# Compressed interaction network over embedding fields with a dense top tower

A Trainium2 kernel in raw Bass, and a series of changes to it. Each change is traced through the code, then its result is given.

The batch runs as eight tiles of 128 rows, each cut into four "pairs" of four embedding dimensions, so 32 pairs pass through a software pipeline spread over five engines. The Pool queue gathers embedding rows, the scalar engine copies them into `rows4`, the PE transposes them into `turned`, and `x4` holds the result with fields on partitions in two slots. The sync engine stores each `x4` slot to the DRAM buffer `wheel` and reads it back as rotated copies in `rot` for layer 1 and as broadcast fields in `xb` for layers 2 and 3. The vector and Pool engines form the products, the PE contracts them with the layer weights in PSUM, and ReLU results are summed over dimensions and fed to a three-layer tower. Every hand-over is ordered by an explicit semaphore count, with a hand-unrolled prologue for the first pairs, and pair 0 gets its rotations on chip without going through `wheel`.

## The inputs

The reference program's inputs, by name, type and shape:

~~~text
dense_ctx: float32 [1024, 16]
ids: int32 [1024, 32]
tbl_0: float32 [1250, 16]
tbl_1: float32 [1000, 16]
tbl_2: float32 [1000, 16]
tbl_3: float32 [12500, 16]
tbl_4: float32 [12500, 16]
tbl_5: float32 [1250, 16]
tbl_6: float32 [1000, 16]
tbl_7: float32 [12500, 16]
tbl_8: float32 [12500, 16]
tbl_9: float32 [1250, 16]
tbl_10: float32 [125000, 16]
tbl_11: float32 [1000, 16]
tbl_12: float32 [1250, 16]
tbl_13: float32 [125000, 16]
tbl_14: float32 [1250, 16]
tbl_15: float32 [125000, 16]
tbl_16: float32 [1250, 16]
tbl_17: float32 [125000, 16]
tbl_18: float32 [125000, 16]
tbl_19: float32 [125000, 16]
tbl_20: float32 [1000, 16]
tbl_21: float32 [1000, 16]
tbl_22: float32 [12500, 16]
tbl_23: float32 [1000, 16]
tbl_24: float32 [1250, 16]
tbl_25: float32 [1250, 16]
tbl_26: float32 [1000, 16]
tbl_27: float32 [12500, 16]
tbl_28: float32 [1000, 16]
tbl_29: float32 [1000, 16]
tbl_30: float32 [125000, 16]
tbl_31: float32 [1250, 16]
W_top1: float32 [208, 512]
b_top1: float32 [512]
W_top2: float32 [512, 256]
b_top2: float32 [256]
W_top3: float32 [256, 1]
L0_rec_W0: float32 [32, 32, 64]
L0_rec_W1: float32 [32, 64, 64]
L0_rec_W2: float32 [32, 64, 64]
~~~

## The kernel

This version passes the check below.

~~~python
from contextlib import ExitStack
import numpy as np
import concourse.bass as bass
from concourse import mybir
F32 = mybir.dt.float32
I32 = mybir.dt.int32
ALU = mybir.AluOpType
ACT = mybir.ActivationFunctionType
SUMS = 5
BATCH, FIELDS, DIM, HID = 1024, 32, 16, 64
P128 = 128
QUAD = 32
TILES = BATCH // P128
DPP = 4
PPT = DIM // DPP
PAIRS = TILES * PPT
COLS = DPP * P128
CHUNK = COLS // 2
ROT = P128 // FIELDS
L1_FULL = FIELDS // 2 // ROT
L1_TILES = L1_FULL + 1
WHEEL = FIELDS + FIELDS // 2
DVE_PAIRS = 3
MT = FIELDS // 4
GROUP = 4
GROUPS = 2 * MT // GROUP
TPC = FIELDS // PPT
TOP1, TOP2 = 512, 256
M1, M2 = TOP1 // P128, TOP2 // P128
HALF = BATCH // 2
def build_program(nc, dense_t, ids, tables, w0_fwd, w0_bwd, w1_cin, w2_cin,
                  w_top1, b_top1, w_top2, b_top2, w_top3, y_out):
    ctx = ExitStack()
    with ctx:
        def sb(name, shape, dt=F32):
            return ctx.enter_context(nc.sbuf_tensor(name, shape, dt))
        def pb(name, shape):
            return ctx.enter_context(nc.psum_tensor(name, shape, F32))
        def sem(name):
            return ctx.enter_context(nc.semaphore(name))
        ids_sb = sb("ids_sb", [P128, FIELDS], I32)
        rows = sb("rows", [P128, FIELDS, DIM])
        rows4 = sb("rows4", [P128, DIM, 4, FIELDS])
        ident = sb("ident", [P128, P128])
        x4 = sb("x4", [P128, 2, COLS])
        rot = sb("rot", [P128, 2, L1_TILES, COLS])
        z1 = sb("z1", [P128, 2, L1_TILES, COLS])
        xb = sb("xb", [P128, PPT, MT, COLS])
        z = sb("z", [P128, 2, 2, GROUP, COLS])
        r12 = sb("r12", [P128, PPT, COLS])
        r3 = sb("r3", [HID, PPT, COLS])
        r = [r12[0:HID, :, :], r12[HID:P128, :, :], r3[:, :, :]]
        zacc = [sb("zacc12", [P128, COLS]), sb("zacc3", [HID, COLS])]
        zsum = [sb("zsum12", [P128, BATCH]), sb("zsum3d", [HID + DIM, BATCH])]
        w0_sb = sb("w0_sb", [P128, L1_TILES, HID])
        w0b_sb = sb("w0b_sb", [P128, L1_FULL, HID])
        w1_sb = sb("w1_sb", [P128, 2 * MT, HID])
        w2_sb = sb("w2_sb", [P128, 2 * MT, HID])
        wt1_sb = sb("wt1_sb", [P128, 2, TOP1])
        wt2_sb = sb("wt2_sb", [P128, M1, TOP2])
        wt3_sb = sb("wt3_sb", [P128, M2])
        bt1_sb = sb("bt1_sb", [P128, M1])
        bt2_sb = sb("bt2_sb", [P128, M2])
        rot0_rows = z[:, 1, :, :, :].rearrange("p s g n -> p (s g n)")[:, 0:DPP * FIELDS * (FIELDS // 2 + 1)]\
            .rearrange("p (d w) -> p d w", d=DPP)
        h1 = xb[:, 0, :, :].rearrange("p (h m) n -> p h m n", h=2)
        h2 = xb[:, 1, 0:2 * M2, :].rearrange("p (h m) n -> p h m n", h=2)
        y_sb = xb[0:1, 2, 0:2, :].rearrange("p h n -> p (h n)")
        wheel = nc.dram_tensor("wheel", (PPT, WHEEL, COLS), F32, kind="Internal").ap()
        xk = [pb(f"xk{n}", [P128, 2, COLS]) for n in (2, 3)]
        acc1 = pb("acc_l1", [P128, COLS])
        acc = [pb(f"acc_l23_{n}", [P128, COLS]) for n in range(2)]
        turned = pb("turned", [P128, COLS])
        rot0_ps = [xk[0][:, 0, :], xk[0][:, 1, :], xk[1][:, 0, :], xk[1][:, 1, :], acc[0][0:FIELDS, :]]
        h1_ps = [xk[0][:, 0, :], xk[0][:, 1, :], xk[1][:, 0, :], xk[1][:, 1, :]]
        h2_ps = [acc[0][:, :], acc[1][:, :]]
        y_ps = [turned[0:1, :], acc1[QUAD:QUAD + 1, :]]
        ids_loaded = [sem(f"ids_loaded{c}") for c in range(PPT)]
        gathered = [sem(f"gathered{c}") for c in range(PPT)]
        gather_let_go = sem("gather_let_go")
        ident_zero, ident_ready = sem("ident_zero"), sem("ident_ready")
        cin_w_loaded = [sem("w0_loaded"), sem("w1_loaded"), sem("w2_loaded")]
        w0_ready = sem("w0_ready")
        tower_loaded = sem("tower_loaded")
        rows_spread = sem("rows_spread")
        pair_turned = sem("pair_turned")
        rot0_spread = sem("rot0_spread")
        rot0_turned = sem("rot0_turned")
        x4_ready = sem("x4_ready")
        wheel_stored = [sem(f"wheel_stored{s}") for s in range(2)]
        rot_loaded = [sem(f"rot_loaded{s}") for s in range(2)]
        xb_loaded = [sem(f"xb_loaded{s}") for s in range(PPT)]
        z1_ready = sem("z1_ready")
        l1_done = sem("l1_done")
        z_ready = [sem("z2_ready"), sem("z3_ready")]
        z_used = [sem("z2_used"), sem("z3_used")]
        r_ready = [sem(f"r{n}_ready") for n in (1, 2, 3)]
        xk_ready = [sem("xk2_ready"), sem("xk3_ready")]
        summed = [sem("summed12"), sem("summed3")]
        h1_done, h1_ready = sem("h1_done"), sem("h1_ready")
        h2_done, h2_ready = sem("h2_done"), sem("h2_ready")
        y_done, y_ready, y_stored = sem("y_done"), sem("y_ready"), sem("y_stored")
        def wait(eng, s, value):
            if not isinstance(value, int) or value > 0:
                eng.wait_ge(s, value)
        def in_range(t):
            return not isinstance(t, int) or 0 <= t < PAIRS
        def alone(p):
            return in_range(p - 3) != in_range(p - 5)
        def steps(eng, step, last, first=0, peeled=2):
            for tile in range(first, peeled):
                for j in range(PPT):
                    step(tile, j)
            with eng.Fori(peeled, last + 1) as tile:
                for j in range(PPT):
                    step(tile, j)
            for tile in range(last + 1, TILES + 2):
                for j in range(PPT):
                    step(tile, j)
        block = ctx.enter_context(nc.Block())
        @block.sync
        def _(sp):
            def load_ids(tile, c):
                sp.dma_start(ids_sb[:, TPC * c:TPC * (c + 1)],
                             ids[bass.ts(tile, P128), TPC * c:TPC * (c + 1)]).then_inc(ids_loaded[c], 16)
            for c in range(PPT):
                load_ids(0, c)
            sp.dma_start(w0_sb[:, 0:L1_FULL, :], w0_fwd[:, 0:L1_FULL, :]).then_inc(cin_w_loaded[0], 16)
            sp.dma_start(w0_sb[0:FIELDS, L1_FULL, :], w0_fwd[0:FIELDS, L1_FULL, :]).then_inc(cin_w_loaded[0], 16)
            sp.dma_start(w0b_sb[:, :, :], w0_bwd).then_inc(cin_w_loaded[0], 16)
            sp.dma_start(w1_sb[:, :, :], w1_cin).then_inc(cin_w_loaded[1], 16)
            sp.dma_start(w2_sb[:, :, :], w2_cin).then_inc(cin_w_loaded[2], 16)
            for dst, src in ((wt1_sb[:, 0, :], w_top1[0:P128, :]), (wt1_sb[0:HID + DIM, 1, :], w_top1[P128:, :]),
                             (wt2_sb[:, :, :], w_top2), (wt3_sb[:, :], w_top3), (bt1_sb[:, :], b_top1),
                             (bt2_sb[:, :], b_top2), (zsum[1][HID:HID + DIM, :], dense_t)):
                sp.dma_start(dst, src).then_inc(tower_loaded, 16)
            def spread_fields(t, jj):
                wait(sp, z_ready[1], GROUPS * (t - 4) + GROUPS)
                for q in range(4):
                    src = wheel[jj, q:, :]
                    src = bass.AP(src.tensor, src.offset, [[0, QUAD], [4 * COLS, MT], [1, COLS]])
                    sp.dma_start(xb[QUAD * q:QUAD * (q + 1), jj, :, :], src).then_inc(xb_loaded[jj], 16)
            def step(tile, j):
                t = PPT * tile + j
                slot = j % 2
                if in_range(t - 2) and not (isinstance(t, int) and t < PPT + 2):
                    spread_fields(t - 2, (j - 2) % PPT)
                if in_range(t):
                    sp.wait_ge(x4_ready, t + 1)
                    sp.dma_start(wheel[j], x4[0:WHEEL, slot, :]).then_inc(wheel_stored[slot], 16)
                    sp.wait_ge(wheel_stored[slot], 16 * (2 * tile + j // 2 + 1))
                    for g in range(ROT if not isinstance(t, int) or t > 0 else 0):
                        tiles = L1_TILES if g == 0 else L1_FULL
                        src = wheel[j, g:, :]
                        src = bass.AP(src.tensor, src.offset, [[COLS, FIELDS], [ROT * COLS, tiles], [1, COLS]])
                        sp.dma_start(rot[FIELDS * g:FIELDS * (g + 1), slot, 0:tiles, :], src)\
                            .then_inc(rot_loaded[slot], 16)
                if isinstance(t, int) and t < PPT:
                    spread_fields(t, j)
                c = (j + 2) % PPT
                nxt = tile + (1 if j < 2 else 2)
                if not isinstance(nxt, int) or nxt < TILES:
                    sp.wait_ge(gathered[c], 16 * TPC * nxt)
                    load_ids(nxt, c)
            for c in range(2):
                sp.wait_ge(gathered[c], 16 * TPC)
                load_ids(1, c)
            steps(sp, step, TILES - 3)
            sp.wait_ge(y_ready, 2)
            sp.dma_start(y_out, y_sb).then_inc(y_stored, 16)
            sp.wait_ge(y_stored, 16)
        @block.gpsimd
        def _(pool):
            def gather(tile, c):
                pool.wait_ge(ids_loaded[c], 16 * (tile + 1))
                wait(pool, rows_spread, PPT * tile)
                pool.sem_inc(gather_let_go, 1)
                for n in range(TPC * c, TPC * (c + 1)):
                    pool.indirect_dma_start(
                        out=rows[:, n, :], out_offset=None, in_=tables[n],
                        in_offset=bass.IndirectOffsetOnAxis(ap=ids_sb[:, n:n + 1], axis=0),
                    ).then_inc(gathered[c], 16)
            def dim_sum(n, tile, jj):
                if jj == 0:
                    return
                t = PPT * tile + jj
                out, zs = (r12, zsum[0]) if n == 0 else (r3, zsum[1][0:HID, :])
                pool.wait_ge(r_ready[n + 1], t + 1)
                wait(pool, summed[n], SUMS * tile + jj - 1)
                first = out[:, 0, :] if jj == 1 else zacc[n][:, :]
                pool.tensor_tensor(zacc[n][:, :], first, out[:, jj, :], ALU.add).then_inc(summed[n], 1)
                if jj == PPT - 1:
                    pool.wait_ge(summed[n], SUMS * tile + 3)
                    pool.tensor_tensor(zacc[n][:, 0:CHUNK], zacc[n][:, 0:CHUNK], zacc[n][:, CHUNK:COLS], ALU.add)\
                        .then_inc(summed[n], 1)
                    pool.wait_ge(summed[n], SUMS * tile + 4)
                    pool.tensor_tensor(zs[:, bass.ts(tile, P128)], zacc[n][:, 0:P128], zacc[n][:, P128:CHUNK], ALU.add)\
                        .then_inc(summed[n], 1)
            pool.memset(ident[:, :], 0.0).then_inc(ident_zero, 1)
            pool.wait_ge(ident_zero, 1)
            pool.affine_select(out=ident[:, :], in_=ident[:, :], compare_op=ALU.not_equal, fill=1.0, base=0,
                               pattern=[[-1, P128]], channel_multiplier=1).then_inc(ident_ready, 1)
            for c in range(PPT):
                gather(0, c)
            def step(tile, j):
                t = PPT * tile + j - 1
                if in_range(t) and not (isinstance(t, int) and t < DVE_PAIRS):
                    slot = (j - 1) % 2
                    if isinstance(t, int) and t == DVE_PAIRS:
                        pool.wait_ge(z1_ready, 2 * DVE_PAIRS)
                    pool.wait_ge(rot_loaded[slot], 16 * ROT * (2 * tile + (j - 1) // 2 + slot))
                    pool.wait_ge(x4_ready, t + 1)
                    wait(pool, l1_done, t - 1)
                    pool.tensor_tensor(z1[:, slot, 0:L1_FULL, :],
                                       x4[:, slot, :].unsqueeze(1).broadcast_to([P128, L1_FULL, COLS]),
                                       rot[:, slot, 0:L1_FULL, :], ALU.mult).then_inc(z1_ready, 1)
                    pool.tensor_tensor(z1[0:FIELDS, slot, L1_FULL, :], x4[0:FIELDS, slot, :],
                                       rot[0:FIELDS, slot, L1_FULL, :], ALU.mult).then_inc(z1_ready, 1)
                if not isinstance(tile, int) or tile + 1 < TILES:
                    gather(tile + 1, j)
                for n in range(2):
                    lag = 4 + 2 * n
                    i, jj = tile + (j - lag) // PPT, (j - lag) % PPT
                    if not isinstance(i, int) or 0 <= i < TILES:
                        dim_sum(n, i, jj)
            steps(pool, step, TILES - 2)
        @block.scalar
        def _(act):
            def spread_rows(tile, pairs=range(PPT)):
                if pairs[0] == 0:
                    for c in range(PPT):
                        act.wait_ge(gathered[c], 16 * TPC * (tile + 1))
                    wait(act, pair_turned, PPT * tile)
                for jj in pairs:
                    dims = slice(DPP * jj, DPP * (jj + 1))
                    src = rows[:, :, dims].rearrange("p m d -> p d m").unsqueeze(2).broadcast_to([P128, DPP, 4, FIELDS])
                    nc.scalar.activation(rows4[:, dims, :, :], src, ACT.Copy).then_inc(rows_spread, 1)
            def relu(n, tile, jj, done, done_at, sums, halves):
                act.wait_ge(done, done_at)
                wait(act, summed[n // 2], SUMS * (tile - 1) + max(jj, 1))
                if halves:
                    for c in range(2):
                        last = nc.scalar.activation(r[n][:, jj, CHUNK * c:CHUNK * (c + 1)],
                                                    sums[HID * c:HID * (c + 1), 0:CHUNK], ACT.Relu)
                else:
                    side = HID * (n - 1)
                    last = nc.scalar.activation(r[n][:, jj, :], sums[side:side + HID, :], ACT.Relu)
                last.then_inc(r_ready[n], 1)
            def spread(n, t, jj, u):
                act.wait_ge(r_ready[n], t + 1)
                wait(act, z_ready[n], GROUPS * (t - 1) + GROUPS // 2 * (u + 1))
                if u == 0:
                    for q in (0, 2):
                        last = nc.scalar.activation(xk[n][QUAD * q:QUAD * (q + 2), 0, :], r[n][:, jj, :], ACT.Copy)
                else:
                    for q in range(4):
                        k0 = QUAD * ((q + 1) % 2)
                        last = nc.scalar.activation(xk[n][QUAD * q:QUAD * (q + 1), 1, :], r[n][k0:k0 + QUAD, jj, :],
                                                    ACT.Copy)
                last.then_inc(xk_ready[n], 1)
            def to_sbuf(p, tile, j):
                slot = j % 2
                act.wait_ge(pair_turned, p + 1)
                wait(act, z1_ready, 2 * (p - 2) + 2)
                wait(act, xb_loaded[j], 16 * 4 * tile)
                nc.scalar.activation(x4[:, slot, :], turned[:, :], ACT.Copy).then_inc(x4_ready, 1)
            nc.scalar.preload_act_table(ACT.Relu)
            def step(tile, j):
                p = PPT * tile + j
                t1, t2 = p - 2, p - 4
                if in_range(t1):
                    relu(0, tile + (j - 2) // PPT, (j - 2) % PPT, l1_done, t1 + 1, acc1, True)
                    if isinstance(t1, int) and t1 == 2:
                        spread_rows(1)
                    spread(0, t1, (j - 2) % PPT, 0)
                if in_range(t2):
                    spread(1, t2, j, 0)
                if in_range(p):
                    to_sbuf(p, tile, j)
                if in_range(t1):
                    spread(0, t1, (j - 2) % PPT, 1)
                if in_range(t2):
                    spread(1, t2, j, 1)
                if j == PPT - 1 and (not isinstance(tile, int) or tile + 1 < TILES):
                    spread_rows(tile + 1)
                t = p - 3
                if in_range(t):
                    relu(1, tile + (j - 3) // PPT, (j - 3) % PPT, z_used[0], GROUPS * (t + 1), acc[j % 2], alone(p))
                t = p - 5
                if in_range(t):
                    relu(2, tile + (j - 5) // PPT, (j - 5) % PPT, z_used[1], GROUPS * (t + 1), acc[j % 2], alone(p))
            spread_rows(0, range(2))
            to_sbuf(0, 0, 0)
            spread_rows(0, range(2, PPT))
            to_sbuf(1, 0, 1)
            act.wait_ge(wheel_stored[0], 16)
            to_sbuf(2, 0, 2)
            relu(0, 0, 0, l1_done, 1, acc1, True)
            spread(0, 0, 0, 0)
            spread(0, 0, 0, 1)
            to_sbuf(3, 0, 3)
            relu(0, 0, 1, l1_done, 2, acc1, True)
            spread(0, 1, 1, 0)
            spread(0, 1, 1, 1)
            relu(1, 0, 0, z_used[0], GROUPS, acc[1], True)
            steps(act, step, TILES - 2, first=1, peeled=3)
            act.wait_ge(tower_loaded, 16 * 7)
            for half in range(2):
                for m in range(M1):
                    act.wait_ge(h1_done, M1 * half + m + 1)
                    nc.scalar.activation(h1[:, half, m, :], h1_ps[m], ACT.Relu, bias=bt1_sb[:, m:m + 1])\
                        .then_inc(h1_ready, 1)
            for half in range(2):
                for m in range(M2):
                    act.wait_ge(h2_done, M2 * half + m + 1)
                    nc.scalar.activation(h2[:, half, m, :], h2_ps[m], ACT.Relu, bias=bt2_sb[:, m:m + 1])\
                        .then_inc(h2_ready, 1)
            for half in range(2):
                act.wait_ge(y_done, half + 1)
                nc.scalar.activation(y_sb[:, HALF * half:HALF * (half + 1)], y_ps[half], ACT.Copy).then_inc(y_ready, 1)
        @block.vector
        def _(dve):
            dve.wait_ge(cin_w_loaded[0], 48)
            for lo, hi, a in ((QUAD, 2 * QUAD, 0), (2 * QUAD, P128, 0), (0, P128, 1)):
                b = L1_FULL if a else 1
                nc.vector.tensor_tensor(w0_sb[lo:hi, a:b, :], w0_sb[lo:hi, a:b, :], w0b_sb[lo:hi, a:b, :],
                                        ALU.add).then_inc(w0_ready, 1)
            def products(n, t, s, tile_s, g):
                u, v0 = g // 2, GROUP * (g % 2)
                if g == 0:
                    dve.wait_ge(xb_loaded[s], 16 * 4 * (tile_s + 1))
                if g % 2 == 0:
                    dve.wait_ge(xk_ready[n], 2 * t + u + 1)
                wait(dve, z_used[n], GROUPS * t + g - 1)
                nc.vector.tensor_tensor(z[:, n, g % 2, :, :], xb[:, s, v0:v0 + GROUP, :],
                                        xk[n][:, u, :].unsqueeze(1).broadcast_to([P128, GROUP, COLS]),
                                        ALU.mult).then_inc(z_ready[n], 1)
            def first_products(t, slot):
                dve.wait_ge(rot_loaded[slot], 16 * ROT * (t // 2 + slot))
                dve.wait_ge(x4_ready, t + 1)
                wait(dve, l1_done, t - 1)
                nc.vector.tensor_tensor(z1[:, slot, 0:L1_FULL, :],
                                        x4[:, slot, :].unsqueeze(1).broadcast_to([P128, L1_FULL, COLS]),
                                        rot[:, slot, 0:L1_FULL, :], ALU.mult).then_inc(z1_ready, 1)
                nc.vector.tensor_tensor(z1[0:FIELDS, slot, L1_FULL, :], x4[0:FIELDS, slot, :],
                                        rot[0:FIELDS, slot, L1_FULL, :], ALU.mult).then_inc(z1_ready, 1)
            def step(tile, j):
                for g in range(GROUPS):
                    for n, lag in ((0, 3), (1, 5)):
                        t = PPT * tile + j - lag
                        if in_range(t):
                            products(n, t, (j - lag) % PPT, tile + (j - lag) // PPT, g)
                    if isinstance(tile, int) and PPT * tile + j == PPT and g == 1:
                        first_products(2, 0)
            dve.wait_ge(rows_spread, 1)
            for s0, s1 in ((0, 2 * ROT), (2 * ROT, FIELDS // 2 + 1)):
                src = rows4[:, 0:DPP, 0, s0:]
                src = bass.AP(src.tensor, src.offset, [list(src.ap[0]), list(src.ap[1]), [1, s1 - s0], [1, FIELDS]])
                nc.vector.tensor_copy(rot0_rows[:, :, FIELDS * s0:FIELDS * s1].rearrange("p d (s m) -> p d s m", m=FIELDS),
                                      src).then_inc(rot0_spread, 1)
            dve.wait_ge(x4_ready, 1)
            for n in range(2):
                dve.wait_ge(rot0_turned, n + 1)
                last = nc.vector.tensor_tensor(z1[:, 0, 2 * n:2 * n + 2, :],
                                               x4[:, 0, :].unsqueeze(1).broadcast_to([P128, 2, COLS]),
                                               xk[n][:, :, :], ALU.mult)
            last.then_inc(z1_ready, 1)
            dve.wait_ge(rot0_turned, 3)
            nc.vector.tensor_tensor(z1[0:FIELDS, 0, L1_FULL, :], x4[0:FIELDS, 0, :], rot0_ps[L1_FULL],
                                    ALU.mult).then_inc(z1_ready, 1)
            for g in range(GROUPS):
                products(0, 0, 0, 0, g)
                if g == 1:
                    first_products(1, 1)
            steps(dve, step, TILES - 1, first=1)
        @block.tensor
        def _(pe):
            pe.wait_ge(ident_ready, 1)
            def layer1(t, slot, tiles=range(L1_TILES)):
                if tiles[0] == 0:
                    pe.wait_ge(z1_ready, 2 * t + 2)
                    wait(pe, r_ready[0], t)
                for k in tiles:
                    rows_k = P128 if k < L1_FULL else FIELDS
                    for c in range(2):
                        last = nc.tensor.matmul(acc1[HID * c:HID * (c + 1), 0:CHUNK], w0_sb[0:rows_k, k, :],
                                                z1[0:rows_k, slot, k, CHUNK * c:CHUNK * (c + 1)],
                                                start=k == 0, stop=k == L1_TILES - 1)
                if tiles[-1] == L1_TILES - 1:
                    last.then_inc(l1_done, 1)
            weights = (w1_sb, w2_sb)
            def both_layers(p, bank, g):
                pe.wait_ge(z_ready[0], GROUPS * (p - 3) + g + 1)
                pe.wait_ge(z_ready[1], GROUPS * (p - 5) + g + 1)
                for v in range(GROUP):
                    k = GROUP * g + v
                    for n in range(2):
                        last = nc.tensor.matmul(acc[bank][HID * n:HID * (n + 1), :], weights[n][:, k, :],
                                                z[:, n, g % 2, v, :], start=k == 0, stop=k == 2 * MT - 1)
                        if v == GROUP - 1:
                            last.then_inc(z_used[n], 1)
            def one_layer(n, t, bank, g):
                pe.wait_ge(z_ready[n], GROUPS * t + g + 1)
                for v in range(GROUP):
                    k = GROUP * g + v
                    for c in range(2):
                        last = nc.tensor.matmul(acc[bank][HID * c:HID * (c + 1), 0:CHUNK], weights[n][:, k, :],
                                                z[:, n, g % 2, v, CHUNK * c:CHUNK * (c + 1)],
                                                start=k == 0, stop=k == 2 * MT - 1)
                last.then_inc(z_used[n], 1)
            def turn(p, j):
                pe.wait_ge(rows_spread, p + 1)
                wait(pe, x4_ready, p)
                for d in range(DPP):
                    last = nc.tensor.transpose(turned[:, P128 * d:P128 * (d + 1)],
                                               rows4[:, DPP * j + d, :, :].rearrange("p g m -> p (g m)"), ident[:, :])
                last.then_inc(pair_turned, 1)
            def step(tile, j):
                p = PPT * tile + j
                if in_range(p - 3) or in_range(p - 5):
                    wait(pe, r_ready[1], min(p - 4, PAIRS) if isinstance(p, int) else p - 4)
                    wait(pe, r_ready[2], p - 6)
                for g in range(GROUPS):
                    if isinstance(tile, int) and p == PPT:
                        if g == 2:
                            layer1(2, 0)
                    elif g < GROUPS - 1 and in_range(p - 2):
                        layer1(p - 2, j % 2, range(2 * g, min(2 * g + 2, L1_TILES)))
                    if g == GROUPS - 1 and in_range(p):
                        turn(p, j)
                    if in_range(p - 3) and in_range(p - 5):
                        both_layers(p, j % 2, g)
                    elif in_range(p - 3):
                        one_layer(0, p - 3, j % 2, g)
                    elif in_range(p - 5):
                        one_layer(1, p - 5, j % 2, g)
            turn(0, 0)
            for k in range(L1_TILES):
                width = P128 if k < L1_FULL else FIELDS
                if k % 2 == 0 and k < L1_FULL:
                    pe.wait_ge(rot0_spread, k // 2 + 1)
                for d in range(DPP):
                    last = nc.tensor.transpose(rot0_ps[k][:, P128 * d:P128 * (d + 1)],
                                               rot0_rows[:, d, P128 * k:P128 * k + width], ident[:, :])
                if k % 2 == 1 or k == L1_FULL:
                    last.then_inc(rot0_turned, 1)
            turn(1, 1)
            turn(2, 2)
            pe.wait_ge(w0_ready, 3)
            layer1(0, 0)
            turn(3, 3)
            pe.wait_ge(cin_w_loaded[1], 16)
            pe.wait_ge(cin_w_loaded[2], 16)
            for g in range(GROUPS):
                if g == 2:
                    layer1(1, 1)
                one_layer(0, 0, 1, g)
            steps(pe, step, TILES - 1, first=1)
            pe.wait_ge(tower_loaded, 16 * 7)
            for half in range(2):
                cols = slice(HALF * half, HALF * (half + 1))
                for n in range(2):
                    pe.wait_ge(summed[n], SUMS * (TILES // 2) * (half + 1))
                for m in range(M1):
                    if half == 0:
                        pe.wait_ge(z_ready[m // 2], GROUPS * PAIRS)
                    else:
                        pe.wait_ge(h1_ready, m + 1)
                    ms = slice(P128 * m, P128 * (m + 1))
                    nc.tensor.matmul(h1_ps[m], wt1_sb[:, 0, ms], zsum[0][:, cols], start=True, stop=False)
                    nc.tensor.matmul(h1_ps[m], wt1_sb[0:HID + DIM, 1, ms], zsum[1][:, cols], start=False, stop=True)\
                        .then_inc(h1_done, 1)
            for half in range(2):
                for m in range(M2):
                    if half == 0:
                        pe.wait_ge(r_ready[2], PAIRS)
                    else:
                        pe.wait_ge(h2_ready, m + 1)
                    for k in range(M1):
                        pe.wait_ge(h1_ready, M1 * half + k + 1)
                        last = nc.tensor.matmul(h2_ps[m], wt2_sb[:, k, P128 * m:P128 * (m + 1)], h1[:, half, k, :],
                                                start=k == 0, stop=k == M1 - 1)
                    last.then_inc(h2_done, 1)
            pe.wait_ge(x4_ready, PAIRS)
            for k in range(M2):
                for half in range(2):
                    pe.wait_ge(h2_ready, M2 * half + k + 1)
                    last = nc.tensor.matmul(y_ps[half], wt3_sb[:, k:k + 1], h2[:, half, k, :], start=k == 0, stop=k == M2 - 1)
                    if k == M2 - 1:
                        last.then_inc(y_done, 1)
def rotated(w):
    m = np.arange(FIELDS)[None, :, None]
    s = np.arange(ROT)[:, None, None] + ROT * np.arange(L1_TILES)[None, None, :]
    other = (m + s) % FIELDS
    fwd = w[m, other].reshape(P128, L1_TILES, HID)
    bwd = w[other, m].reshape(P128, L1_TILES, HID)[:, :L1_FULL]
    return np.ascontiguousarray(fwd), np.ascontiguousarray(bwd)
def interleaved(w):
    q = np.arange(4)[:, None, None, None]
    hh = np.arange(QUAD)[None, :, None, None]
    u = np.arange(2)[None, None, :, None]
    v = np.arange(MT)[None, None, None, :]
    out = w[4 * v + q, QUAD * ((q + u) % 2) + hh]
    return np.ascontiguousarray(out.reshape(P128, 2 * MT, HID))
def kernel(**inputs):
    import concourse.bacc as bacc
    from concourse.bass_utils import run_bass_kernel_spmd
    a = {k: np.asarray(v) for k, v in inputs.items()}
    w0_fwd, w0_bwd = rotated(a["L0_rec_W0"])
    arrays = {
        "dense_t": np.ascontiguousarray(a["dense_ctx"].T),
        "ids": a["ids"],
        "w0_fwd": w0_fwd, "w0_bwd": w0_bwd,
        "w1_cin": interleaved(a["L0_rec_W1"]), "w2_cin": interleaved(a["L0_rec_W2"]),
        "w_top1": a["W_top1"],
        "b_top1": np.ascontiguousarray(a["b_top1"].reshape(M1, P128).T),
        "w_top2": np.ascontiguousarray(a["W_top2"].reshape(M1, P128, TOP2).transpose(1, 0, 2)),
        "b_top2": np.ascontiguousarray(a["b_top2"].reshape(M2, P128).T),
        "w_top3": np.ascontiguousarray(a["W_top3"].reshape(M2, P128).T),
    }
    for n in range(FIELDS):
        arrays[f"tbl_{n}"] = a[f"tbl_{n}"]
    nc = bacc.Bacc("TRN2", target_bir_lowering=False, num_devices=1)
    aps = {k: nc.dram_tensor(k, v.shape, mybir.dt.from_np(v.dtype), kind="ExternalInput").ap()
           for k, v in arrays.items()}
    y = nc.dram_tensor("y", (1, BATCH), F32, kind="ExternalOutput").ap()
    build_program(nc, aps["dense_t"], aps["ids"], [aps[f"tbl_{n}"] for n in range(FIELDS)],
                  aps["w0_fwd"], aps["w0_bwd"], aps["w1_cin"], aps["w2_cin"], aps["w_top1"],
                  aps["b_top1"], aps["w_top2"], aps["b_top2"], aps["w_top3"], y)
    result = run_bass_kernel_spmd(nc, [arrays], core_ids=[0])
    return result.results[0]["y"].reshape(BATCH, 1)
~~~

## The check

Each version is built for the chip and then run in the instruction-level simulator with its race detector on. The run must end, and the outputs must be finite and agree with the reference within bounds. A version can fail by a data race (a PSUM bank conflict among them), a semaphore race, a deadlock, NaN or inf, wrong values, a read of memory that it has not written, or a refusal by the build. The simulator fills memory that was never written with NaN and refuses most reads of bytes that still belong to an earlier tile.

## Change 1, to the kernel above

~~~diff
--- before.py
+++ after.py
@@ -449,11 +449,10 @@
             pe.wait_ge(w0_ready, 3)
             layer1(0, 0)
             turn(3, 3)
+            layer1(1, 1)
             pe.wait_ge(cin_w_loaded[1], 16)
             pe.wait_ge(cin_w_loaded[2], 16)
             for g in range(GROUPS):
-                if g == 2:
-                    layer1(1, 1)
                 one_layer(0, 0, 1, g)
             steps(pe, step, TILES - 1, first=1)
             pe.wait_ge(tower_loaded, 16 * 7)
~~~

The change moves the PE's call `layer1(1, 1)` from between the second and third `one_layer` groups of the first pair to just after `turn(3, 3)`, ahead of the weight waits. Two things are to be checked: whether the `z1_ready` count that `layer1(1, 1)` awaits can be reached before any `one_layer` raises `z_used[0]`, and whether `relu` has read the first pair's `acc1` before `layer1(1, 1)` overwrites it.

`layer1(1, 1)` awaits `z1_ready` at `2 * t + 2`, which is 4. The vector engine raises 2 in its prologue for pair 0 and 2 in `first_products(1, 1)`, which stands after `products(0, 0, 0, 0, g)` for g = 0 and 1. Those calls evaluate `GROUPS * t + g - 1` to -1 and 0, and `wait` emits nothing for either. They need `xb_loaded[0]` at 64 from `spread_fields(0, 0)`, and `xk_ready[0]` at 1, which follows `layer1(0, 0)` through `relu` and `spread`. `first_products(1, 1)` needs `rot_loaded[1]` at 64 and `x4_ready` at 2, and both follow from `turn(1, 1)`, earlier on the PE. Count 4 is reached; g = 2 is the first to wait on `z_used[0]`.

The second wait in `layer1` is `wait(pe, r_ready[0], t)`, at 1. `relu(0, 0, 0, l1_done, 1, acc1, True)` reads the two halves of `acc1` in two activations and increments on the second. The Trainium skill's TensorE page makes the ScalarE queue strict FIFO, so both reads precede the overwrite. `w0_sb` is covered by `pe.wait_ge(w0_ready, 3)` above.

Verdict: it passes the check.

Result: the version passed the check.

## Change 2, to the kernel above

~~~diff
--- before.py
+++ after.py
@@ -61,8 +61,6 @@
         wt3_sb = sb("wt3_sb", [P128, M2])
         bt1_sb = sb("bt1_sb", [P128, M1])
         bt2_sb = sb("bt2_sb", [P128, M2])
-        rot0_rows = z[:, 1, :, :, :].rearrange("p s g n -> p (s g n)")[:, 0:DPP * FIELDS * (FIELDS // 2 + 1)]\
-            .rearrange("p (d w) -> p d w", d=DPP)
         h1 = xb[:, 0, :, :].rearrange("p (h m) n -> p h m n", h=2)
         h2 = xb[:, 1, 0:2 * M2, :].rearrange("p (h m) n -> p h m n", h=2)
         y_sb = xb[0:1, 2, 0:2, :].rearrange("p h n -> p (h n)")
@@ -84,8 +82,7 @@
         tower_loaded = sem("tower_loaded")
         rows_spread = sem("rows_spread")
         pair_turned = sem("pair_turned")
-        rot0_spread = sem("rot0_spread")
-        rot0_turned = sem("rot0_turned")
+        first_rot_turned = sem("first_rot_turned")
         x4_ready = sem("x4_ready")
         wheel_stored = [sem(f"wheel_stored{s}") for s in range(2)]
         rot_loaded = [sem(f"rot_loaded{s}") for s in range(2)]
@@ -350,28 +347,11 @@
                         t = PPT * tile + j - lag
                         if in_range(t):
                             products(n, t, (j - lag) % PPT, tile + (j - lag) // PPT, g)
-                    if isinstance(tile, int) and PPT * tile + j == PPT and g == 1:
-                        first_products(2, 0)
-            dve.wait_ge(rows_spread, 1)
-            for s0, s1 in ((0, 2 * ROT), (2 * ROT, FIELDS // 2 + 1)):
-                src = rows4[:, 0:DPP, 0, s0:]
-                src = bass.AP(src.tensor, src.offset, [list(src.ap[0]), list(src.ap[1]), [1, s1 - s0], [1, FIELDS]])
-                nc.vector.tensor_copy(rot0_rows[:, :, FIELDS * s0:FIELDS * s1].rearrange("p d (s m) -> p d s m", m=FIELDS),
-                                      src).then_inc(rot0_spread, 1)
-            dve.wait_ge(x4_ready, 1)
-            for n in range(2):
-                dve.wait_ge(rot0_turned, n + 1)
-                last = nc.vector.tensor_tensor(z1[:, 0, 2 * n:2 * n + 2, :],
-                                               x4[:, 0, :].unsqueeze(1).broadcast_to([P128, 2, COLS]),
-                                               xk[n][:, :, :], ALU.mult)
-            last.then_inc(z1_ready, 1)
-            dve.wait_ge(rot0_turned, 3)
-            nc.vector.tensor_tensor(z1[0:FIELDS, 0, L1_FULL, :], x4[0:FIELDS, 0, :], rot0_ps[L1_FULL],
-                                    ALU.mult).then_inc(z1_ready, 1)
+            first_products(0, 0)
+            first_products(1, 1)
             for g in range(GROUPS):
                 products(0, 0, 0, 0, g)
-                if g == 1:
-                    first_products(1, 1)
+            first_products(2, 0)
             steps(dve, step, TILES - 1, first=1)
         @block.tensor
         def _(pe):
@@ -436,14 +416,13 @@
                         one_layer(1, p - 5, j % 2, g)
             turn(0, 0)
             for k in range(L1_TILES):
-                width = P128 if k < L1_FULL else FIELDS
-                if k % 2 == 0 and k < L1_FULL:
-                    pe.wait_ge(rot0_spread, k // 2 + 1)
                 for d in range(DPP):
-                    last = nc.tensor.transpose(rot0_ps[k][:, P128 * d:P128 * (d + 1)],
-                                               rot0_rows[:, d, P128 * k:P128 * k + width], ident[:, :])
-                if k % 2 == 1 or k == L1_FULL:
-                    last.then_inc(rot0_turned, 1)
+                    copies = rows4[:, d, 0:2, :].rearrange("p g m -> p (g m)")
+                    for g in range(ROT if k < L1_FULL else 1):
+                        shift = ROT * k + g
+                        last = nc.tensor.matmul(rot0_ps[k][FIELDS * g:FIELDS * (g + 1), P128 * d:P128 * (d + 1)],
+                                                copies[:, shift:shift + FIELDS], ident[:, :], start=True, stop=True)
+            last.then_inc(first_rot_turned, 1)
             turn(1, 1)
             turn(2, 2)
             pe.wait_ge(w0_ready, 3)
~~~

The change drops `rot0_rows`, builds the first rotation in `rot0_ps` with shifted matmuls, and has the vector engine call `first_products` for the first three pairs around the first `products` loop. Two things are to be checked: whether the matmul writes into `rot0_ps` are ordered before `spread` reuses the `xk` banks, and whether `rot` slot 0 holds the first pair's rotations when `first_products(0, 0)` reads it.

The shifted matmuls write the `xk` banks and `acc[0]` on the PE before `layer1(0, 0)`, and matmuls complete in program order. `spread(0, 0, 0, 0)`, the first scalar write to `xk[0]`, waits for `r_ready[0]` at 1. That comes from `relu(0, 0, 0, l1_done, 1, acc1, True)`, which waits for `l1_done`, raised by the last matmul of `layer1(0, 0)`. The rotation writes are therefore finished before `spread` starts, and this place holds.

`first_products(0, 0)` evaluates `16 * ROT * (t // 2 + slot)` to 64 * (0 + 0) = 0, so its wait on `rot_loaded[0]` passes at once. It then multiplies by `rot[:, slot, 0:L1_FULL, :]`. The sync engine's loop `for g in range(ROT if not isinstance(t, int) or t > 0 else 0)` has zero trips at t = 0, so slot 0 is first loaded at t = 2. That load follows `x4_ready` at 3, and `to_sbuf(2, 0, 2)` raises it only after `z1_ready` reaches 2, the very count `first_products(0, 0)` produces. The read therefore always meets a `rot` slot that has never been written.

Verdict: it reads memory that it has not written, or goes out of bounds.

Result: the version read memory that it had not written, or went out of bounds.

~~~text
RuntimeError: Attempt to read data for sbuf tensor rot (id: 11) accessed memory that's uninitialized
~~~

## Change 3, to the kernel above

~~~diff
--- before.py
+++ after.py
@@ -61,8 +61,6 @@
         wt3_sb = sb("wt3_sb", [P128, M2])
         bt1_sb = sb("bt1_sb", [P128, M1])
         bt2_sb = sb("bt2_sb", [P128, M2])
-        rot0_rows = z[:, 1, :, :, :].rearrange("p s g n -> p (s g n)")[:, 0:DPP * FIELDS * (FIELDS // 2 + 1)]\
-            .rearrange("p (d w) -> p d w", d=DPP)
         h1 = xb[:, 0, :, :].rearrange("p (h m) n -> p h m n", h=2)
         h2 = xb[:, 1, 0:2 * M2, :].rearrange("p (h m) n -> p h m n", h=2)
         y_sb = xb[0:1, 2, 0:2, :].rearrange("p h n -> p (h n)")
@@ -84,8 +82,7 @@
         tower_loaded = sem("tower_loaded")
         rows_spread = sem("rows_spread")
         pair_turned = sem("pair_turned")
-        rot0_spread = sem("rot0_spread")
-        rot0_turned = sem("rot0_turned")
+        first_rot_turned = sem("first_rot_turned")
         x4_ready = sem("x4_ready")
         wheel_stored = [sem(f"wheel_stored{s}") for s in range(2)]
         rot_loaded = [sem(f"rot_loaded{s}") for s in range(2)]
@@ -293,7 +290,6 @@
             to_sbuf(0, 0, 0)
             spread_rows(0, range(2, PPT))
             to_sbuf(1, 0, 1)
-            act.wait_ge(wheel_stored[0], 16)
             to_sbuf(2, 0, 2)
             relu(0, 0, 0, l1_done, 1, acc1, True)
             spread(0, 0, 0, 0)
@@ -352,20 +348,13 @@
                             products(n, t, (j - lag) % PPT, tile + (j - lag) // PPT, g)
                     if isinstance(tile, int) and PPT * tile + j == PPT and g == 1:
                         first_products(2, 0)
-            dve.wait_ge(rows_spread, 1)
-            for s0, s1 in ((0, 2 * ROT), (2 * ROT, FIELDS // 2 + 1)):
-                src = rows4[:, 0:DPP, 0, s0:]
-                src = bass.AP(src.tensor, src.offset, [list(src.ap[0]), list(src.ap[1]), [1, s1 - s0], [1, FIELDS]])
-                nc.vector.tensor_copy(rot0_rows[:, :, FIELDS * s0:FIELDS * s1].rearrange("p d (s m) -> p d s m", m=FIELDS),
-                                      src).then_inc(rot0_spread, 1)
             dve.wait_ge(x4_ready, 1)
+            dve.wait_ge(first_rot_turned, 1)
             for n in range(2):
-                dve.wait_ge(rot0_turned, n + 1)
                 last = nc.vector.tensor_tensor(z1[:, 0, 2 * n:2 * n + 2, :],
                                                x4[:, 0, :].unsqueeze(1).broadcast_to([P128, 2, COLS]),
                                                xk[n][:, :, :], ALU.mult)
             last.then_inc(z1_ready, 1)
-            dve.wait_ge(rot0_turned, 3)
             nc.vector.tensor_tensor(z1[0:FIELDS, 0, L1_FULL, :], x4[0:FIELDS, 0, :], rot0_ps[L1_FULL],
                                     ALU.mult).then_inc(z1_ready, 1)
             for g in range(GROUPS):
@@ -436,14 +425,14 @@
                         one_layer(1, p - 5, j % 2, g)
             turn(0, 0)
             for k in range(L1_TILES):
-                width = P128 if k < L1_FULL else FIELDS
-                if k % 2 == 0 and k < L1_FULL:
-                    pe.wait_ge(rot0_spread, k // 2 + 1)
                 for d in range(DPP):
-                    last = nc.tensor.transpose(rot0_ps[k][:, P128 * d:P128 * (d + 1)],
-                                               rot0_rows[:, d, P128 * k:P128 * k + width], ident[:, :])
-                if k % 2 == 1 or k == L1_FULL:
-                    last.then_inc(rot0_turned, 1)
+                    src = rows4[:, d, 0, ROT * k:]
+                    if k < L1_FULL:
+                        src = bass.AP(src.tensor, src.offset, [list(src.ap[0]), [1, ROT], [1, FIELDS]])
+                    else:
+                        src = rows4[:, d, 0:2, :].rearrange("p g m -> p (g m)")[:, ROT * k:ROT * k + FIELDS]
+                    last = nc.tensor.transpose(rot0_ps[k][:, P128 * d:P128 * (d + 1)], src, ident[:, :])
+            last.then_inc(first_rot_turned, 1)
             turn(1, 1)
             turn(2, 2)
             pe.wait_ge(w0_ready, 3)
~~~

The change transposes overlapping windows of `rows4` straight into `rot0_ps` instead of copying them to `rot0_rows`, signals once through `first_rot_turned`, and removes the scalar engine's `wheel_stored[0]` wait. Two things are to be checked: whether `nc.tensor.transpose` accepts the windowed `src` and yields its columns in shift-then-field order, and whether the store of `x4` slot 0 to `wheel` finishes before `to_sbuf(2, 0, 2)` overwrites that slot.

For k below 4, `src` is built with `[list(src.ap[0]), [1, ROT], [1, FIELDS]]`, a partition step followed by two free dimensions. Column 32g + m is then element 4k + g + m, which is the shift-then-field order that `w0_sb` holds. The Trainium skill's TensorE page gives a transpose as `in.T @ identity`, which makes `src` the stationary operand. The build takes that operand with one free dimension. Two free dimensions with counts above 1 merge only where the outer step equals the inner step times its count, here 1 * 32 = 32. The outer step is 1, because the windows overlap, so `src` keeps two free dimensions. The first such call, at k = 0 and d = 0, cannot be lowered.

The diff holds a second fault. The store of `x4` slot 0 reports on `wheel_stored[0]`. `to_sbuf(2, 0, 2)` is left with `pair_turned` at 3 and `z1_ready` at 2, raised by the PE and the vector engine from `rows4` and `rot0_ps`, and neither follows the store. The refused transpose is met first, since the program is built before any engine runs.

Verdict: the build refuses it.

Result: the version was refused by the build.

~~~text
AssertionError: matmul: the stationary operand (lhsT) lowers to [[2048, 128], [1, 4], [1, 32]], which must be a [K, M] pattern with exactly one free dimension (got 3 dims including the partition dim); slice or rearrange lhsT so its free dims merge (the compiler back end: "RHS AP can only have one free dimension")
  line 516, in kernel: build_program(nc, aps["dense_t"], aps["ids"], [aps[f"tbl_{n}"] for n in range(FIELDS)],
  line 365, in build_program: @block.tensor
  line 434, in _: last = nc.tensor.transpose(rot0_ps[k][:, P128 * d:P128 * (d + 1)], src, ident[:, :])
~~~

## Change 4, on top of change 1

~~~diff
--- before.py
+++ after.py
@@ -61,8 +61,6 @@
         wt3_sb = sb("wt3_sb", [P128, M2])
         bt1_sb = sb("bt1_sb", [P128, M1])
         bt2_sb = sb("bt2_sb", [P128, M2])
-        rot0_rows = z[:, 1, :, :, :].rearrange("p s g n -> p (s g n)")[:, 0:DPP * FIELDS * (FIELDS // 2 + 1)]\
-            .rearrange("p (d w) -> p d w", d=DPP)
         h1 = xb[:, 0, :, :].rearrange("p (h m) n -> p h m n", h=2)
         h2 = xb[:, 1, 0:2 * M2, :].rearrange("p (h m) n -> p h m n", h=2)
         y_sb = xb[0:1, 2, 0:2, :].rearrange("p h n -> p (h n)")
@@ -84,8 +82,7 @@
         tower_loaded = sem("tower_loaded")
         rows_spread = sem("rows_spread")
         pair_turned = sem("pair_turned")
-        rot0_spread = sem("rot0_spread")
-        rot0_turned = sem("rot0_turned")
+        first_rot_turned = sem("first_rot_turned")
         x4_ready = sem("x4_ready")
         wheel_stored = [sem(f"wheel_stored{s}") for s in range(2)]
         rot_loaded = [sem(f"rot_loaded{s}") for s in range(2)]
@@ -352,20 +349,13 @@
                             products(n, t, (j - lag) % PPT, tile + (j - lag) // PPT, g)
                     if isinstance(tile, int) and PPT * tile + j == PPT and g == 1:
                         first_products(2, 0)
-            dve.wait_ge(rows_spread, 1)
-            for s0, s1 in ((0, 2 * ROT), (2 * ROT, FIELDS // 2 + 1)):
-                src = rows4[:, 0:DPP, 0, s0:]
-                src = bass.AP(src.tensor, src.offset, [list(src.ap[0]), list(src.ap[1]), [1, s1 - s0], [1, FIELDS]])
-                nc.vector.tensor_copy(rot0_rows[:, :, FIELDS * s0:FIELDS * s1].rearrange("p d (s m) -> p d s m", m=FIELDS),
-                                      src).then_inc(rot0_spread, 1)
             dve.wait_ge(x4_ready, 1)
+            dve.wait_ge(first_rot_turned, 1)
             for n in range(2):
-                dve.wait_ge(rot0_turned, n + 1)
                 last = nc.vector.tensor_tensor(z1[:, 0, 2 * n:2 * n + 2, :],
                                                x4[:, 0, :].unsqueeze(1).broadcast_to([P128, 2, COLS]),
                                                xk[n][:, :, :], ALU.mult)
             last.then_inc(z1_ready, 1)
-            dve.wait_ge(rot0_turned, 3)
             nc.vector.tensor_tensor(z1[0:FIELDS, 0, L1_FULL, :], x4[0:FIELDS, 0, :], rot0_ps[L1_FULL],
                                     ALU.mult).then_inc(z1_ready, 1)
             for g in range(GROUPS):
@@ -436,14 +426,13 @@
                         one_layer(1, p - 5, j % 2, g)
             turn(0, 0)
             for k in range(L1_TILES):
-                width = P128 if k < L1_FULL else FIELDS
-                if k % 2 == 0 and k < L1_FULL:
-                    pe.wait_ge(rot0_spread, k // 2 + 1)
                 for d in range(DPP):
-                    last = nc.tensor.transpose(rot0_ps[k][:, P128 * d:P128 * (d + 1)],
-                                               rot0_rows[:, d, P128 * k:P128 * k + width], ident[:, :])
-                if k % 2 == 1 or k == L1_FULL:
-                    last.then_inc(rot0_turned, 1)
+                    copies = rows4[:, d, 0:2, :].rearrange("p g m -> p (g m)")
+                    for g in range(ROT if k < L1_FULL else 1):
+                        shift = ROT * k + g
+                        last = nc.tensor.matmul(rot0_ps[k][FIELDS * g:FIELDS * (g + 1), P128 * d:P128 * (d + 1)],
+                                                copies[:, shift:shift + FIELDS], ident[:, :], start=True, stop=True)
+            last.then_inc(first_rot_turned, 1)
             turn(1, 1)
             turn(2, 2)
             pe.wait_ge(w0_ready, 3)
~~~

The change replaces the `rot0_rows` copies and their transposes with identity matmuls of shifted `rows4` windows into `rot0_ps`, signalled once by `first_rot_turned`. Two things are to be checked: whether each `copies` window lands the fields of its `shift` on the partitions of `rot0_ps` that `w0_sb` expects, and whether the one `first_rot_turned` increment covers every `rot0_ps` write that the vector engine then reads.

`copies` is `rows4[:, d, 0:2, :]`, 64 columns holding the 32 fields twice. The matmul with `ident` puts column `shift + m` on partition 32g + m, so with `shift = ROT * k + g` that partition holds field (m + 4k + g) mod 32. `rotated` builds `fwd` from `w[m, other]` with `other = (m + s) % FIELDS` and s = g + 4k, reshaped to the same partition 32g + m and tile k. `x4` holds field m there. The furthest window, at k = 4, ends at 16 + 32 = 48, inside 64. `turn(0, 0)` has already waited for `rows_spread` at 1, which covers dims 0 to 3.

There are 64 matmuls for k = 0 to 3 and 4 for k = 4. The increment sits on the last, and the Trainium skill's TensorE page says matmuls end in program order, so `first_rot_turned` at 1 covers all 68. Each has `start=True`, which clears status bits and leaves earlier columns' data. The vector engine waits before its three multiplies. `spread` rewrites `xk` only after `z1_ready` at 2, `l1_done` and `r_ready[0]`.

Verdict: it passes the check.

Result: the version passed the check.

## Change 5, on top of change 4

~~~diff
--- before.py
+++ after.py
@@ -152,8 +152,8 @@
                         src = bass.AP(src.tensor, src.offset, [[COLS, FIELDS], [ROT * COLS, tiles], [1, COLS]])
                         sp.dma_start(rot[FIELDS * g:FIELDS * (g + 1), slot, 0:tiles, :], src)\
                             .then_inc(rot_loaded[slot], 16)
-                if isinstance(t, int) and t < PPT:
-                    spread_fields(t, j)
+                if isinstance(t, int) and 1 <= t <= PPT:
+                    spread_fields(t - 1, (j - 1) % PPT)
                 c = (j + 2) % PPT
                 nxt = tile + (1 if j < 2 else 2)
                 if not isinstance(nxt, int) or nxt < TILES:
@@ -438,10 +438,11 @@
             pe.wait_ge(w0_ready, 3)
             layer1(0, 0)
             turn(3, 3)
-            layer1(1, 1)
             pe.wait_ge(cin_w_loaded[1], 16)
             pe.wait_ge(cin_w_loaded[2], 16)
             for g in range(GROUPS):
+                if g == 2:
+                    layer1(1, 1)
                 one_layer(0, 0, 1, g)
             steps(pe, step, TILES - 1, first=1)
             pe.wait_ge(tower_loaded, 16 * 7)
~~~

The change issues `spread_fields` for each of the first four pairs one step later on the sync queue, and returns `layer1(1, 1)` to between the second and third `one_layer` groups. Two things are to be checked: whether the sync engine's waits ahead of each delayed `spread_fields` can be met without the `xb_loaded` counts it raises, and whether each `wheel[j]` keeps its pair's data until the delayed read ends.

Steps t = 1 to 4 now issue `spread_fields` for pairs 0 to 3, behind `x4_ready` at 2, 3, 4 and 5. Counts 2 and 3 come from `to_sbuf(1, 0, 1)` and `to_sbuf(2, 0, 2)`, whose `xb_loaded` waits are 0. Count 4 needs `z1_ready` at 4 from `first_products(1, 1)`, behind `products` on `xb_loaded[0]`, already issued at t = 1. Count 5, from `to_sbuf(4, 1, 0)`, follows `l1_done` at 3. The PE reaches `layer1(2, 0)` after pair 1's first two groups, which need `xb_loaded[1]`, issued at t = 2. The `gathered` waits of steps 0 to 3 need gathers that hang on `ids_loaded` and `rows_spread`, not on `xb_loaded`. No wait needs a count that is still queued behind it. `layer1(1, 1)` at g = 2 needs only `z1_ready` at 4 and `r_ready[0]` at 1.

`wheel[j]` is next stored at t = 4 + j, behind `x4_ready` at 5 + j. The `to_sbuf` raising that count waits for `xb_loaded[j]` at `16 * 4 * tile` = 64. One `spread_fields` makes four DMAs of 16, and pair 4's comes only at t = 6, so 64 means that the `spread_fields` reads of `wheel[j]` have all ended. Pair 3's read, issued at t = 4, precedes t = 7.

Verdict: it passes the check.

Result: the version passed the check.
